# A change to a kernel

A Trainium2 kernel in raw Bass for eight cores. Each change is traced through the code before it is run; then its result is given, and at the end why.

## The inputs

From the reference program:

~~~python
kernel_name = 'mk_hybrid_d1_jaxref_1024_4c5985'
~~~

The reference program's inputs, by name, type and shape, before any split over the cores:

~~~text
L0_attn_a_x: float32 [8, 2048, 1024]
L0_attn_a_w_in: float32 [3072, 1024]
L0_attn_a_b_in: float32 [3072]
L0_attn_a_w_out: float32 [1024, 1024]
L0_attn_a_b_out: float32 [1024]
L0_attn_b_ln_g: float32 [1024]
L0_attn_b_ln_b: float32 [1024]
L0_attn_b_Wq: float32 [1024, 1024]
L0_attn_b_Wkv: float32 [1024, 128]
L0_attn_b_null_kv: float32 [2, 64]
L0_attn_b_null_attn_bias: float32 [16]
L0_attn_b_pb_w0: float32 [1, 1024]
L0_attn_b_pb_b0: float32 [1024]
L0_attn_b_pb_ln0_g: float32 [1024]
L0_attn_b_pb_ln0_b: float32 [1024]
L0_attn_b_pb_w1: float32 [1024, 1024]
L0_attn_b_pb_b1: float32 [1024]
L0_attn_b_pb_ln1_g: float32 [1024]
L0_attn_b_pb_ln1_b: float32 [1024]
L0_attn_b_pb_w2: float32 [1024, 16]
L0_attn_b_pb_b2: float32 [16]
L0_attn_b_Wo: float32 [1024, 1024]
L0_attn_b_out_ln_g: float32 [1024]
L0_attn_b_out_ln_b: float32 [1024]
L0_ffn_gate_W: float32 [1024, 8]
L0_ffn_W1: float32 [8, 1024, 512]
L0_ffn_b1: float32 [8, 512]
L0_ffn_W2: float32 [8, 512, 1024]
L0_ffn_b2: float32 [8, 1024]
L0_ffn_Ws1: float32 [1024, 512]
L0_ffn_bs1: float32 [512]
L0_ffn_Ws2: float32 [512, 1024]
L0_ffn_bs2: float32 [1024]
L0_ffn_route_scale: float32 []
~~~

## The kernel

This version passes the check below. Parts that the changes do not touch are left out, as marked.

~~~python
import contextlib
import numpy as np
import concourse.bass as bass
import concourse.mybir as mybir
from concourse.bass_utils import run_bass_kernel_spmd
F32 = mybir.dt.float32
BF16 = mybir.dt.bfloat16
AF = mybir.ActivationFunctionType
Alu = mybir.AluOpType
AX = mybir.AxisListType.X
NCORES = 8
L = 2048
D = 1024
NLT = 16
# ... lines 15 to 20 left out
TILE = [8 * (k % 3) + k // 3 for k in range(NTILE)]
NYS = 4096 + 128 * NCOL
def ts(i, n=128):
    return slice(i * n, (i + 1) * n)
def build_nc():
# ... lines 26 to 28 left out
    X = din("x", [L, D])
# ... lines 30 to 72 left out
    OUT = nc.dram_tensor("out", [L, D], F32, kind="ExternalOutput").ap()
    def dscr(name, shape, dtype=BF16):
        return nc.dram_tensor(name, shape, dtype, kind="Internal")
    WinT_b = dscr("winT_b", [24, 128, 8, 128]).ap()
    WoutT_b = dscr("woutT_b", [8, 128, 1024]).ap()
    W1_b = dscr("w1_b", [8, 128, 4, 8, 128]).ap()
    W2_b = dscr("w2_b", [8, 128, 4, 1024]).ap()
    Ws1_b = dscr("ws1_b", [128, 4, 8, 128]).ap()
    Ws2_b = dscr("ws2_b", [128, 4, 1024]).ap()
    XN = dscr("xn", [L, D]).ap()
    YS = dscr("ys", [NYS, D], F32).ap()
    TBLh = dscr("tbl", [NHEAD, TW])
    TBL = TBLh.ap()
    NBh = dscr("nullb", [NHEAD, 1], F32)
    stack = contextlib.ExitStack()
    sm = {n: stack.enter_context(nc.semaphore(n)) for n in (
        "a_exp", "a_oproj", "a_pj", "a_pjm", "a_qk", "a_ratio", "a_recip",
        "a_red", "a_res", "a_sum",
        "b_av", "b_bias_ev", "b_bias_mm", "b_bvrow", "b_exp", "b_flip",
        "b_kev", "b_lnd", "b_mul", "b_norm", "b_nullz", "b_onorm", "b_oproj",
        "b_proj", "b_qev", "b_qk", "b_rb", "b_rec", "b_res",
        "b_rstd", "b_sumsq", "b_var", "b_vev", "b_vlog",
        "b_vmm", "b_vones", "b_vrev", "b_wscaled", "c_ones", "c_rs",
        "d_cast", "d_const", "d_eb0",
        "d_ffn_cast", "d_nb", "d_out", "d_outln",
        "d_pbw1", "d_tbl", "d_wkv", "d_wo", "d_wq",
        "d_b2", "d_xn", "d_ws", "f_oh", "f_map", "f_xidx", "f_b1", "f_first", "f_gb",
        "f_gelu", "f_gext", "f_gl", "f_gsum", "f_gtr", "f_m", "f_rank",
        "f_res", "f_rt", "f_sgelu", "f_sig", "f_sres", "f_sw1", "f_sw2",
        "f_t", "f_tot", "f_totb", "f_w1", "f_w2", "f_widx", "f_xt", "f_yev",
        "ln_aggr", "ln_copy", "ln_log", "ln_norm", "ln_rstd", "ln_stats",
# ... lines 104 to 110 stand in the diff
    for n in (
        "d_w1", "d_w2", "d_xs",
    ):
        sm[n] = [stack.enter_context(nc.semaphore(f"{n}{i}"))
                 for i in range(3)]
    for n in ("d_ys", "d_yg"):
        sm[n] = [stack.enter_context(nc.semaphore(f"{n}{i}"))
                 for i in range(4)]
    sm["d_x"] = [stack.enter_context(nc.semaphore(f"d_x{i}"))
                 for i in range(4)]
    sm["d_win"] = [stack.enter_context(nc.semaphore(f"d_win{i}"))
                   for i in range(6)]
    sm["d_eb"] = [stack.enter_context(nc.semaphore(f"d_eb{i}r"))
                  for i in range(4)]
    def sbuf(name, shape, dtype):
        return stack.enter_context(nc.sbuf_tensor(name, shape, dtype))
    stream = sbuf("stream", [128, NLT, 1024], F32)
    xnT = sbuf("xnT", [128, 8, 2048], BF16)
    arA = sbuf("arA", [128, 24576], BF16)
    arB = sbuf("arB", [128, 8192], BF16)
    arC = sbuf("arC", [128, 10240], BF16)
    arD = sbuf("arD", [128, 6144], BF16)
    xn_tok = sbuf("xn_tok", [128, 2, 1024], BF16)
    ident = sbuf("identb", [128, 128], BF16)
    ident32f = sbuf("ident32f", [128, 128], F32)
    ones1 = sbuf("ones1", [1, 128], BF16)
    ones1f = sbuf("ones1f", [1, 128], F32)
    onesc = sbuf("onesc", [128, 1], BF16)
    cm8 = sbuf("cm8", [128, 1], F32)
    epsb = sbuf("epsb", [128, 1], F32)
    eps2b = sbuf("eps2b", [128, 1], F32)
    lnscr = sbuf("lnscr", [128, 12], F32)
    bnst = sbuf("bnst", [128, 4, 6], F32)
# ... lines 144 to 156 left out
    pbc = sbuf("pbc", [128, 6, 8], F32)
    pbb2c = sbuf("pbb2c", [16, 1], F32)
    lnb = sbuf("lnb", [128, 4, 16], F32)
    lnmv = sbuf("lnmv", [128, 16, 2], F32)
    onrm = lnb.ap().rearrange("p a b -> p (a b)").rearrange(
        "p (a b) -> p a b", b=4)
    Sa = sbuf("Sa", [128, 2, 64], F32)
    Ra = sbuf("Ra", [128, 2, 64], F32)
    bqk = sbuf("bqk", [128, 9], F32)
    gwt = sbuf("gwt", [128, 2, 16], F32)
    gext = sbuf("gext", [128, 16, 9], BF16)
    widx = sbuf("widx", [128, NTILE], mybir.dt.uint32)
    b1all = sbuf("b1all", [128, NTILE, 4], F32)
    routef = sbuf("routef", [128, 230], F32)
    routeb = sbuf("routeb", [128, 536], BF16)
    psA_h = stack.enter_context(nc.psum_tensor("psA", [128, 2048], F32))
    psB_h = stack.enter_context(nc.psum_tensor("psB", [128, 2048], F32))
    psA = psA_h.ap()
    psB = psB_h.ap()
    psA_bf = psA_h.ap().bitcast(BF16)
    psB_bf = psB_h.ap().bitcast(BF16)
    def cb(ar, off, shape):
        v = ar.ap()[:, off:off + int(np.prod(shape))]
        if len(shape) > 1:
            names = " ".join(f"d{i}" for i in range(len(shape)))
            v = v.rearrange(f"p ({names}) -> p {names}",
                            **{f"d{i}": s for i, s in enumerate(shape)})
        return v
    def cf(ar, off, shape):
        v = ar.ap().bitcast(F32)[:, off // 2:off // 2 + int(np.prod(shape))]
        if len(shape) > 1:
            names = " ".join(f"d{i}" for i in range(len(shape)))
            v = v.rearrange(f"p ({names}) -> p {names}",
                            **{f"d{i}": s for i, s in enumerate(shape)})
# ... lines 191 to 196 stand in the diff
    wrow = cb(arC, 0, [1024])[0:65, :]
    prow = cb(arC, 1024, [2048])[0:65, :]
    p0sq = [cb(arC, 3072, [512]), cb(arC, 3584, [512])]
    mtile = cb(arC, 4096, [512])
    rtile = cb(arC, 4608, [512])
    pmean = cf(arC, 5120, [512])
    pmsq = cf(arC, 6144, [512])
    pvar = cf(arC, 7168, [512])
    xn0 = cb(arD, 0, [4, 1024])
    onesf = cf(arD, 4096, [128])
    posc = cf(arD, 4352, [16])
    rcol = cf(arD, 4384, [6, 16])
    pco = cf(arD, 4576, [5, 8])
    pcs = cf(arD, 4656, [8])
    pc5 = cf(arD, 4672, [8])
    rowt = cb(arD, 4688, [48])
    rowst = cb(arD, 4736, [128])[0:48, :]
    w0T = cf(arD, 4864, [8])
    vT = cb(arA, 0, [8, 2048])
    qkb = cb(arA, 16384, [2, 2, 2048])
    woa = cb(arB, 0, [8, 1024])
    wring = cb(arC, 0, [6, 8, 128])
    esum = [cf(arC, 6144, [1024]), xn_tok.ap().rearrange(
        "p a c -> p (a c)").bitcast(F32)]
    swp = [cb(arB, 0, [3072]), cb(arB, 3072, [3072]), cb(arC, 0, [3072])]
    def qswap(p):
        return swp[2 if p == 7 else p % 2][:, 0:2048]
    def kswap(p):
        return swp[2 if p == 7 else p % 2][:, 2048:3072]
    escr = cb(arD, 0, [1024])
    RhT = cb(arD, 1024, [2, 128])[0:32, :, :]
# ... lines 228 to 245 left out
    xnTf = xnT.ap().rearrange("p a c -> p (a c)")
# ... lines 247 to 255 left out
    before, tbefore = routeb[:, 0:128], routeb[:, 128:256]
# ... lines 257 to 275 left out
    optT = xnT
# ... lines 277 to 313 left out
    def abank(u):
        return (psA[:, 0:1024], psA[:, 1024:2048], psB[:, 0:1024])[u % 3]
# ... lines 316 to 333 left out
    def sbank(n):
        return psA[:, (n % 2) * 1024:(n % 2) * 1024 + 1024].rearrange(
# ... lines 336 to 339 left out
    def ybank(lt):
        return (psA, psB)[lt % 4 // 2][:, ts(lt % 2, 1024)]
# ... lines 342 to 362 left out
    def ln_stats(v, st, lt):
        pa, g = lt % 2, (st - 1) * 16 + lt
        v.bn_stats(bnst[:, 2 * pa, :], stream[:, lt, 0:512])
        v.bn_stats(bnst[:, 2 * pa + 1, :],
                   stream[:, lt, 512:1024]).then_inc(sm["ln_stats"], 1)
        v.wait_ge(sm["ln_stats"], g + 1)
        v.bn_aggr(lnscr[:, 4 * pa:4 * pa + 2],
                  bnst[:, 2 * pa:2 * pa + 2, :].rearrange("p a b -> p (a b)")
                  ).then_inc(sm["ln_aggr"], 1)
    def ln_rstd(a, st, lt):
        pa, g = lt % 2, (st - 1) * 16 + lt
        a.wait_ge(sm["ln_aggr"], g + 1)
        if g >= 2:
            a.wait_ge(sm["ln_norm"], g + 15)
        a.activation(lnscr[:, 4 * pa + 2:4 * pa + 3],
                     lnscr[:, 4 * pa + 1:4 * pa + 2], AF.Ln,
                     bias=eps2b[:] if st == 2 else epsb[:],
                     scale=1.00001 if st == 2 else 1.0
                     ).then_inc(sm["ln_log"], 1)
        a.wait_ge(sm["ln_log"], g + 1)
        a.activation(lnscr[:, 4 * pa + 3:4 * pa + 4],
                     lnscr[:, 4 * pa + 2:4 * pa + 3], AF.Exp,
                     scale=-0.5).then_inc(sm["ln_rstd"], 1)
    def xrow(st, lt):
        if st == 0:
            return xn0[:, lt % 4, :]
        return xtok[:, lt, :] if st in FFN_LN else xn_tok[:, lt % 2, :]
    def ln_norm(v, st, lt):
        pa, g = lt % 2, (st - 1) * 16 + lt
        v.wait_ge(sm["ln_rstd"], g + 1)
        v.tensor_scalar(xrow(st, lt), stream[:, lt, :],
                        lnscr[:, 4 * pa:4 * pa + 1],
                        lnscr[:, 4 * pa + 3:4 * pa + 4],
                        op0=Alu.subtract, op1=Alu.mult
                        ).then_inc(sm["ln_norm"], 1)
    def ln_transpose(t, st, lt):
        base = 2048 + (lt % 2) * 1024
        t.wait_ge(sm["ln_norm"], st * 16 + lt + 1)
        for j in range(8):
            i = t.transpose(psB_bf[:, base + j * 128:base + (j + 1) * 128],
                            xrow(st, lt)[:, ts(j)], ident[:])
        i.then_inc(sm["ln_trans"], 1)
    def ln_copy(v, st, lt):
        base = 2048 + (lt % 2) * 1024
        v.wait_ge(sm["ln_trans"], st * 16 + lt + 1)
        v.tensor_copy(xnT[:, :, lt * 128:(lt + 1) * 128],
                      psB_bf[:, base:base + 1024].rearrange(
                          "p (a c) -> p a c", a=8)
                      ).then_inc(sm["ln_copy"], 1)
    def ln_vector(v, st, lts):
        ln_stats(v, st, lts[0])
        for i, lt in enumerate(lts):
            ln_norm(v, st, lt)
            if i + 1 < len(lts):
                ln_stats(v, st, lts[i + 1])
            ln_copy(v, st, lt)
    def sync_prog(e):
        for dst, src in [(w0T, PbW0T), (posc, PosC),
                         (binT[:], BinT), (b1T[:], B1T), (bs1T[:], Bs1T),
                         (rsb[:], RS), (lngT[:], LnG), (tb16[:, 2:3], NabC),
                         (pbc[:, 0, :], PbB0), (pbc[:, 1, :], PbL0G),
                         (pbc[:, 2, :], PbL0B), (pbc[:, 3, :], PbB1),
                         (pbc[:, 4, :], PbL1G), (pbc[:, 5, :], PbL1B),
                         (pbb2c[:], PbB2), (ident32f[:], Ident),
                         (routef[:], RouteF)]:
            e.dma_start(dst, src).then_inc(sm["d_const"], 16)
        e.wait_ge(sm["p_zero"], 1)
        e.wait_ge(sm["p_dve"], 11)
        for r in range(3):
# ... lines 432 to 437 stand in the diff
                e.wait_ge(sm["p_tbl"], 4)
            if 2 <= p < 7:
                e.wait_ge(sm["a_qk"], 64 * (p - 1))
            for h in range(2):
                own = slice(64 * h, 64 * h + 64)
                other = slice(64 - 64 * h, 128 - 64 * h)
                e.dma_start(qswap(p)[other, :], qkb[own, p % 2, 0, :]
                            ).then_inc(sm["d_swap"], 16)
            e.wait_ge(sm["a_pj"], A_INDEX[("proj", p, 7)] + 1)
            for h in range(2):
                own = slice(64 * h, 64 * h + 64)
                other = slice(64 - 64 * h, 128 - 64 * h)
                e.dma_start(kswap(p)[other, :].rearrange(
                    "p (a c) -> p a c", a=2),
                    qkb[own, p % 2, 1, :].rearrange(
                        "p (a b c) -> p a b c", a=2, b=2)[:, :, 1, :]
                    ).then_inc(sm["d_swap"], 16)
        sync_ffn(e, 0)
        e.wait_ge(sm["d_tbl"], 16)
        for i in range(4):
            e.wait_ge(sm["d_ys"][i], ys_loads(1, i) * 16)
        for i in range(4):
            sync_results(e, 0, i)
        e.dma_start(arA.ap()[:, EBASE:EBASE + 8192].rearrange(
            "p (h x) -> p h x", h=16),
            bass.AP(TBLh, 0, [[1, 128], [TW, 16], [1, 512]])
            ).then_inc(sm["d_eb0"], 16)
        for i in range(4, 2 * NLT):
            sync_results(e, 0, i)
        for g in range(8, NGEN):
# ... lines 468 to 476 left out
        for i in range(2 * NLT):
            sync_results(e, 1, i)
        e.wait_ge(sm["d_out"], NLT * 16)
    def sync_ffn(e, f):
# ... lines 481 to 484 left out
        for lt in range(NLT):
            e.wait_ge(sm["ln_norm"], FFN_LN[f] * 16 + lt + 1)
# ... lines 487 to 494 left out
    def gpsimd_prog(e):
        e.memset(wrow, 0.0)
        e.memset(prow, 0.0).then_inc(sm["p_zero"], 1)
        e.wait_ge(sm["p_zero"], 1)
        for r, src in enumerate([PbW0, B0R, OnesR]):
            e.dma_start(wrow[32 * r:32 * r + 1, :], src
# ... lines 501 to 506 left out
        e.dma_start(pbw1r.rearrange("p a b c -> p (a b c)"),
                    PbW1t.rearrange("p a b c -> p (a b c)")
                    ).then_inc(sm["d_pbw1"], 16)
        e.wait_ge(sm["p_texp"], 1)
        e.wait_ge(sm["p_mask"], 1)
        e.dma_start(TBL, tblsb).then_inc(sm["d_tbl"], 16)
        e.wait_ge(sm["p_max"], 3)
# ... lines 514 to 521 left out
    def gpsimd_attn_a(e):
# ... lines 523 to 526 left out
        e.wait_ge(sm["p_tbl"], 4)
# ... lines 528 to 608 left out
                    weights2(k + 2)
        results(NTILE - 1)
        if f == 0:
            gpsimd_bweights(e)
    def gpsimd_bweights(e):
        e.wait_ge(sm["f_sw2"], 16)
        e.dma_start(wq, Wqm.rearrange("a p c -> p a c")
                    ).then_inc(sm["d_wq"], 16)
        e.wait_ge(sm["f_w2"], 2 * NTILE)
        e.dma_start(wkk, Wkkt).then_inc(sm["d_wkv"], 16)
        e.dma_start(wv, Wvt).then_inc(sm["d_wkv"], 16)
    def gpsimd_attn_b(e):
        e.wait_ge(sm["b_qev"], 32)
        e.wait_ge(sm["b_vrev"], 4)
        e.wait_ge(sm["b_kev"], 4)
        e.dma_start(wores, WoM.rearrange("a p c -> p a c")
                    ).then_inc(sm["d_wo"], 16)
        e.dma_start(outg_b, OutLnG.broadcast_to([128, D])
                    ).then_inc(sm["d_outln"], 16)
        e.dma_start(outb_b, OutLnB.broadcast_to([128, D])
                    ).then_inc(sm["d_outln"], 16)
    def tensor_prog(e):
        e.wait_ge(sm["c_ones"], 1)
        e.matmul(psB[:, 0:1], ones1f[:], rsb[:], start=True, stop=True
                 ).then_inc(sm["p_pe"], 1)
        e.wait_ge(sm["c_rs"], 1)
        e.wait_ge(sm["p_dve"], 3)
        e.matmul(psB[:, 0:5], onesf, pcs[:, 0:5], start=True, stop=True
                 ).then_inc(sm["p_pe"], 1)
        e.wait_ge(sm["d_cast"], 176)
        e.wait_ge(sm["p_dve"], 10)
# ... lines 640 to 657 stand in the diff
        tensor_attn_a(e)
# ... lines 659 to 684 stand in the diff
                tensor_pos_stat(e, rc, fc - 2)
            if rc > 0 and fc % 2 == 1:
                tensor_first_ln(e, 4 * rc - 4 + fc // 2)
    def tensor_first_ln(e, lt):
        if lt >= 2:
            e.wait_ge(sm["ln_copy"], lt - 1)
# ... lines 691 to 699 stand in the diff
            e.wait_ge(sm["p_dve"], 11)
            if rc > 0:
                e.wait_ge(sm["p_post"], 3 * rc)
        e.wait_ge(sm["p_l1_ev"], rc * 8 + fc + 1)
        e.matmul(psB[:, 0:512], ones128, h0fp[rc % 2][:, fc, :],
                 start=(fc == 0), stop=(fc == 7))
        e.wait_ge(sm["p_sq"], rc * 8 + fc + 1)
        e.matmul(psB[:, 512:1024], ones128, p0sq[fc % 2],
                 start=(fc == 0), stop=(fc == 7)).then_inc(sm["p_stat"], 1)
    def tensor_attn_a(e):
        def job(kind, p, i, part=(0, 8)):
            k = A_INDEX[(kind, p, i)]
            ps = pjbank(k)
            if k >= 2 and part[0] == 0:
                e.wait_ge(sm["a_pj"], k - 1)
            if kind == "proj":
                j, lsub = 3 * p + i // 4, i % 4
                if part[0] == 0:
                    e.wait_ge(sm["d_win"][j % 6], (j // 6 + 1) * 16)
                for kk in range(*part):
                    mm = e.matmul(ps, wring[:, j % 6, kk, :],
                                  xnT[:, kk, ts(lsub, 512)],
                                  start=(kk == 0), stop=(kk == 7))
            elif kind == "ratio":
                e.wait_ge(sm["a_ratio"], p + 1)
                mm = e.transpose(ps[0:32, 0:128], Ra[:, p % 2, 0:32],
                                 ident32f[:])
            elif kind == "spread":
                e.wait_ge(sm["a_pj"], A_INDEX[("ratio", p, 0)] + 1)
                for q in range(4):
                    mm = e.matmul(ps[:, ts(q)], hsel[:, 4 * i + q, :],
# ... lines 731 to 741 left out
        e.wait_ge(sm["ln_copy"], 16)
        e.wait_ge(sm["p_tbl"], 4)
# ... lines 744 to 746 left out
        for v in range(256):
# ... lines 748 to 754 left out
            for h in range(2):
                if 2 * v + h >= 3:
                    e.wait_ge(sm["a_exp"], 2 * v + h - 2)
                own = slice(64 * h, 64 * h + 64)
                other = slice(64 - 64 * h, 128 - 64 * h)
# ... lines 760 to 770 left out
                elif jobs and jobs[0][0] == "out":
# ... lines 772 to 777 left out
        for lt in range(NLT):
            if lt % 4 == 0:
                e.wait_ge(sm["a_pj"], A_INDEX[("spread", 7, lt // 4)] + 1)
            for dc in range(2):
                n = lt * 2 + dc
                ps = (psA, psB)[n % 6 // 4][:, ts(n % 6 % 4, 512)]
# ... lines 784 to 794 left out
    def tensor_ffn(e, f):
        st = FFN_LN[f]
        def gate(lt):
            e.wait_ge(sm["ln_copy"], st * 16 + lt + 1)
            for k in range(8):
                mm = e.matmul(psB[:, ts(lt, 8)], xnT[:, k, ts(lt)],
                              gatesb[:, k, :], start=(k == 0), stop=(k == 7))
            mm.then_inc(sm["f_gl"], 1)
        def shared1(lc):
            for m in range(4):
                if lc > 0:
                    e.wait_ge(sm["f_sgelu"], f * 16 + lc * 4 - 3 + m)
                for k in range(8):
                    mm = e.matmul(psA[:, ts(m, 512)], ws1[:, m, k, :],
                                  xnT[:, k, ts(lc, 512)],
# ... lines 810 to 836 left out
        def first(j):
            e.wait_ge(sm["d_w1"][j % 3], slot_loads(f, j) * 16)
            e.wait_ge(sm["f_xt"], 2 * (f * NTILE + j) + 2)
            for m in range(4):
# ... lines 841 to 843 left out
                for k in range(8):
                    o = m * 1024 + k * 128
                    mm = e.matmul(psA[:, ts(m, 256)],
# ... lines 847 to 864 left out
        for lt in range(NLT):
# ... lines 866 to 868 left out
        gate(NLT - 1)
# ... lines 870 to 888 left out
        for lt in range(NLT):
# ... lines 890 to 910 left out
    def tensor_bproj(e, c, i):
# ... lines 912 to 918 left out
        for k in range(8):
            w = wkk[:, k, :] if i == 0 else wq[:, k, ts(i - 1)]
            mm = e.matmul(psA[:, ts(n % 4, 512)], w, xnT[:, k, ts(c, 512)],
                          start=(k == 0), stop=(k == 7))
        mm.then_inc(sm["b_proj"], 1)
    def tensor_bvalues(e, c):
        if c >= 1:
            e.wait_ge(sm["b_vev"], c)
        for j in range(4):
            for k in range(8):
                mm = e.matmul(psB[:, ts(j, 64)], xnT[:, k, ts(4 * c + j)],
# ... lines 930 to 937 left out
    def tensor_attn_b(e):
# ... lines 939 to 953 left out
        for lt in range(4):
# ... lines 955 to 957 left out
        for c in range(4):
            e.wait_ge(sm["ln_copy"], 32 + 4 * c + 4)
# ... lines 960 to 993 left out
                e.wait_ge(sm["b_exp"], n + 1)
            else:
                e.wait_ge(sm["b_mul"], r + 1)
            for h in range(2):
                if t is None:
                    mm = e.matmul(obank(g)[:, h, :], vnul[:, h, :],
                                  pnull[:, g % 2, :], start=False, stop=False)
                else:
                    a = lead(g, t)
                    mm = e.matmul(obank(g)[:, h, a:512], vA[:, t, :],
                                  pring[:, r % 4, h, a:512],
                                  start=first, stop=last)
            mm.then_inc(sm["b_av"], 1)
        for n in range(SLOT0[NGEN] + 3):
            if n < SLOT0[NGEN]:
                g, t, r = SLOTS[n]
                scores(g, n, t)
            if n >= 3:
                g, t, r = SLOTS[n - 3]
                values(g, n - 3, t, r)
        e.wait_ge(sm["d_wo"], 16)
        e.wait_ge(sm["b_exp"], SLOT0[NGEN])
        for lt in range(NLT):
            e.wait_ge(sm["b_norm"], (24, 24, NGEN - 1, NGEN)[min(lt, 3)])
            if lt >= 4:
                e.wait_ge(sm["b_onorm"], lt - 3)
            for i in range(8):
                for dc in range(2):
                    mm = e.matmul(ybank(lt)[:, ts(dc, 512)],
                                  optT[:, i, ts(lt)],
                                  wores[:, i, ts(dc, 512)],
# ... lines 1025 to 1033 stand in the diff
        e.activation(rcol[:, 2, :], rcol[:, 3, :], AF.Ln, bias=epsb[:],
                     scale=1.0).then_inc(sm["p_act"], 1)
# ... lines 1036 to 1083 stand in the diff
                     scale=1.0).then_inc(sm["p_texp"], 1)
        scalar_attn_a(e)
        scalar_ffn(e, 0)
        scalar_attn_b(e)
        scalar_ffn(e, 1)
        for lt in range(NLT):
            e.wait_ge(sm["f_res"], 16 + lt + 1)
            e.dma_start(OUT[ts(lt), :], stream[:, lt, :]
                        ).then_inc(sm["d_out"], 16)
    def scalar_pos_table(e, rc):
# ... lines 1094 to 1108 stand in the diff
            p, qt, half = v // 32, v // 2 % 16, v % 2
            col = half * 32 + h * 16 + qt
            e.wait_ge(sm["a_qk"], u + 1)
            if u % 64 == 0 and p >= 2:
                e.wait_ge(sm["a_ratio"], p - 1)
            if h == 0:
                if v >= 1:
                    e.wait_ge(sm["a_exp"], 2 * v - 1)
                e.activation(escr, abank(u), AF.Exp, bias=-CSTAB, scale=0.125,
                             accum_out=Sa[:, p % 2, col:col + 1]
                             ).then_inc(sm["a_exp"], 1)
            else:
                if v >= 2:
                    e.wait_ge(sm["a_red"], v - 1)
                e.activation(esum[v % 2], abank(u), AF.Exp, bias=-CSTAB,
                             scale=0.125).then_inc(sm["a_exp"], 1)
    def scalar_ffn(e, f):
        for lt in range(NLT):
            ln_rstd(e, FFN_LN[f], lt)
        e.wait_ge(sm["f_gl"], (f + 1) * 16)
        e.activation(rt[0].rearrange("p a b -> p (a b)"), psB[:, 0:128],
                     AF.Sigmoid).then_inc(sm["f_sig"], 1)
        for lc in range(4):
            for m in range(4):
                e.wait_ge(sm["f_sw1"], f * 16 + lc * 4 + m + 1)
                if lc >= 2:
                    e.wait_ge(sm["f_sw2"], f * 16 + (lc - 2) * 4 + 4)
                e.activation(hsh[:, lc % 2, m, :], psA[:, ts(m, 512)],
                             AF.Gelu, bias=bs1T[:, m:m + 1], scale=1.0
                             ).then_inc(sm["f_sgelu"], 1)
        e.wait_ge(sm["f_b1"], f + 1)
        for j in range(NTILE):
            for m in range(4):
# ... lines 1142 to 1144 left out
                e.activation(hd[:, j % 2, m, :], psA[:, ts(m, 256)], AF.Gelu,
                             bias=b1all[:, TILE[j], m:m + 1], scale=1.0
                             ).then_inc(sm["f_gelu"], 1)
    def scalar_attn_b(e):
        for lt in range(4):
            ln_rstd(e, 2, lt)
        e.wait_ge(sm["b_bias_ev"], 1)
        for c in range(4):
            for i in range(1, 9):
# ... lines 1154 to 1157 left out
                e.activation(qT[:, i - 1, ts(c, 512)], psA[:, ts(n % 4, 512)],
                             AF.Identity, bias=bqk[:, i - 1:i], scale=1.0
# ... lines 1160 to 1162 left out
        def reciprocals(g):
            e.wait_ge(sm["b_av"], SLOT0[g + 1])
            ob = obank(g).rearrange("p h x -> p (h x)")
            e.activation(lnden, ob[64:128, :], AF.Ln
# ... lines 1167 to 1170 left out
            e.activation(recip, lnden, AF.Exp, scale=-1.0
                         ).then_inc(sm["b_rec"], 1)
        for g in range(NGEN):
            p = g % 8
            for n, t, r in slots(g):
                e.wait_ge(sm["b_qk"], n + 1)
                if t is None:
                    if g >= 2:
                        e.wait_ge(sm["b_av"], SLOT0[g - 2] + 2)
                    e.activation(pnull[0:2, g % 2, :], sbank(n)[0:2, 0, :],
                                 AF.Exp, bias=nb2[:, p:p + 1], scale=0.125
                                 ).then_inc(sm["b_exp"], 1)
                else:
# ... lines 1184 to 1186 left out
                    e.activation(ering[:, r % 3, :, a:512],
                                 sbank(n)[:, :, a:512], AF.Exp, bias=-CSTAB,
                                 scale=0.125).then_inc(sm["b_exp"], 1)
# ... lines 1190 to 1192 left out
        def rstd(lt):
            e.wait_ge(sm["b_var"], 2 * lt + 2)
            e.activation(onrm[:, lt, 3:4], onrm[:, lt, 2:3], AF.Ln,
                         bias=epsb[:], scale=1.0).then_inc(sm["b_vlog"], 1)
            e.wait_ge(sm["b_vlog"], lt + 1)
            e.activation(onrm[:, lt, 2:3], onrm[:, lt, 3:4], AF.Exp,
                         scale=-0.5).then_inc(sm["b_rstd"], 1)
        for lt in range(NLT):
# ... lines 1201 to 1203 left out
            e.activation(biased[:, 0:1024], ybank(lt), AF.Identity,
                         scale=1.0 / 1024.0, accum_out=onrm[:, lt, 0:1]
# ... lines 1206 to 1208 left out
            e.activation(biased[:, 1024:2048], ybank(lt), AF.Square,
# ... lines 1210 to 1213 left out
        rstd(NLT - 1)
    def vector_prog(e):
        for t, val in [(ones1, 1.0), (onesc, 1.0), (cm8, -CSTAB),
                       (epsb, 1e-5), (eps2b, 1e-10)]:
# ... lines 1218 to 1223 left out
        b0T = pbc[:, 0, :]
# ... lines 1225 to 1231 left out
                        ).then_inc(sm["p_dve"], 1)
        e.memset(onesf, 1.0).then_inc(sm["p_dve"], 1)
        e.wait_ge(sm["p_pe"], 2)
        e.tensor_scalar(pc5[:, 0:5], psB[:, 0:5], 1.0 / 1024.0, None,
                        op0=Alu.mult)
        e.tensor_scalar(pc5[:, 5:6], psB[:, 1:2], 2.0 / 1024.0, None,
                        op0=Alu.mult).then_inc(sm["p_dve"], 1)
        e.wait_ge(sm["p_dve"], 4)
        e.tensor_scalar(rcol[:, 0, :], posc, pc5[:, 3:4], pc5[:, 4:5],
                        op0=Alu.mult, op1=Alu.add)
        e.tensor_scalar(rcol[:, 1, :], posc, pc5[:, 0:1], pc5[:, 5:6],
                        op0=Alu.mult, op1=Alu.add).then_inc(sm["p_dve"], 1)
        e.wait_ge(sm["p_dve"], 5)
        e.tensor_tensor(rcol[:, 2, :], rcol[:, 1, :], posc, Alu.mult)
        e.tensor_tensor(rcol[:, 5, :], rcol[:, 0, :], rcol[:, 0, :], Alu.mult
                        ).then_inc(sm["p_dve"], 1)
        e.wait_ge(sm["p_dve"], 6)
        e.tensor_scalar(rcol[:, 1, :], rcol[:, 2, :], pc5[:, 2:3], None,
                        op0=Alu.add).then_inc(sm["p_dve"], 1)
        e.wait_ge(sm["p_dve"], 7)
        e.tensor_tensor(rcol[:, 3, :], rcol[:, 1, :], rcol[:, 5, :],
                        Alu.subtract).then_inc(sm["p_dve"], 1)
        e.wait_ge(sm["p_dve"], 8)
        e.tensor_scalar(rcol[:, 3, :], rcol[:, 3, :], 0.0, None, op0=Alu.max
                        ).then_inc(sm["p_dve"], 1)
        e.wait_ge(sm["p_act"], 2)
        e.tensor_tensor(rowt[:, 0:16], posc, rcol[:, 4, :], Alu.mult)
        e.tensor_copy(rowt[:, 16:32], rcol[:, 4, :])
        e.scalar_tensor_tensor(rowt[:, 32:48], rcol[:, 0, :], -1.0,
                               rcol[:, 4, :], op0=Alu.mult, op1=Alu.mult
                               ).then_inc(sm["p_dve"], 1)
# ... lines 1263 to 1282 stand in the diff
        e.wait_ge(sm["p_max"], 1)
        e.tensor_scalar(tb16[:, 1:2], tb16[:, 0:1], -1.0, None, op0=Alu.mult
                        ).then_inc(sm["p_max"], 1)
        e.wait_ge(sm["p_max"], 2)
        e.tensor_scalar(tb16[:, 3:4], tb16[:, 2:3], tb16[:, 1:2], -CSTAB,
                        op0=Alu.add, op1=Alu.add).then_inc(sm["p_max"], 1)
        e.memset(tblsb[:, 0:127], 0.0)
        e.memset(tblsb[:, 2175:2176], 0.0).then_inc(sm["p_mask"], 1)
        vector_attn_a(e)
        vector_ffn(e, 0)
        vector_attn_b(e)
        vector_ffn(e, 1)
        for lt in range(NLT):
# ... lines 1296 to 1301 stand in the diff
                e.wait_ge(sm["p_silu1"], (rc - 2) * 8 + fc + 1)
            e.tensor_scalar(h0[:, fc, :],
                            psA[:, 1024 + (fc % 2) * 512:
# ... lines 1305 to 1317 stand in the diff
        e.tensor_scalar(mtile, psB[:, 0:512], 1.0 / 1024.0, None,
                        op0=Alu.mult).then_inc(sm["p_post"], 1)
        e.wait_ge(sm["p_post"], 3 * rc + 1)
        e.tensor_tensor(pmsq, pmean, pmean, Alu.mult).then_inc(sm["p_post"], 1)
        e.wait_ge(sm["p_post"], 3 * rc + 2)
        if rc > 0:
            e.wait_ge(sm["p_mrstd"], rc)
# ... lines 1325 to 1341 stand in the diff
            ps = pjbank(k)
            e.wait_ge(sm["a_pjm"], k + 1)
            if kind == "proj":
                j, lsub = 3 * p + i // 4, i % 4
                if j % 3 < 2 and p >= 2:
                    e.wait_ge(sm["a_qk"], (p - 1) * 64)
                dst = (vT[:, p, ts(lsub, 512)] if j % 3 == 2
                       else qkb[:, p % 2, j % 3, ts(lsub, 512)])
                o = e.tensor_scalar(dst, ps, binT[:, j:j + 1], None,
                                    op0=Alu.add)
            elif kind == "ratio":
                o = e.tensor_copy(RhT[:, p % 2, :], ps[0:32, 0:128])
            elif kind == "spread":
                dst = vT[:, p, ts(i, 512)]
                o = e.tensor_tensor(dst, dst, ps, Alu.mult)
            else:
                dst = stream[:, i // 2, ts(i % 2, 512)]
                o = e.scalar_tensor_tensor(dst, ps, 1.0, dst, op0=Alu.mult,
                                           op1=Alu.add)
            o.then_inc(sm["a_pj"], 1)
        e.wait_ge(sm["d_tbl"], 16)
        for kind, p, i in A_HEAD:
            job(kind, p, i)
        for v in range(256):
            p, qt, half = v // 32, v // 2 % 16, v % 2
            for kind, jp, i in a_jobs(v):
                job(kind, jp, i)
            col = half * 32 + 16 + qt
            e.wait_ge(sm["a_exp"], 2 * v + 2)
            e.tensor_reduce(Sa[:, p % 2, col:col + 1], esum[v % 2],
                            axis=AX, op=Alu.add).then_inc(sm["a_red"], 1)
# ... lines 1373 to 1385 left out
        for n in range(32):
            ps = (psA, psB)[n % 6 // 4][:, ts(n % 6 % 4, 512)]
            dst = stream[:, n // 2, ts(n % 2, 512)]
# ... lines 1389 to 1392 left out
    def vector_route(e, f):
# ... lines 1394 to 1445 left out
        done(e.tensor_scalar(phi, phi, 12582912.0, 12582912.0,
                             op0=Alu.add, op1=Alu.subtract))
# ... lines 1448 to 1509 left out
    def vector_ffn(e, f):
        ln_vector(e, FFN_LN[f], list(range(NLT)))
# ... lines 1512 to 1515 left out
        for lt in range(NLT):
            e.wait_ge(sm["f_sw2"], f * 16 + lt + 1)
            for dc in range(2):
                o = stream[:, lt, ts(dc, 512)]
# ... lines 1520 to 1549 left out
    def vector_combine(e, f, lt):
        for c in range(2):
# ... lines 1552 to 1555 left out
            op = e.scalar_tensor_tensor(
                stream[:, lt, :], yg[i % 4], gwt[:, c, lt:lt + 1],
                stream[:, lt, :], op0=Alu.mult, op1=Alu.add)
# ... lines 1559 to 1579 left out
    def vector_attn_b(e):
# ... lines 1581 to 1594 left out
        for lt in range(NLT):
            ln_norm(e, 2, lt)
            if lt + 1 < NLT:
# ... lines 1598 to 1606 left out
            ln_copy(e, 2, lt)
# ... lines 1608 to 1623 left out
        for g in range(NGEN):
# ... lines 1625 to 1627 left out
            for n, t, r in slots(g):
# ... lines 1629 to 1639 left out
                if g >= 1 and t == 3:
                    if 8 <= g < 8 + NLT:
                        o = stream[:, g - 8, :]
# ... lines 1643 to 1648 left out
        def variance(lt):
# ... lines 1650 to 1654 left out
            e.scalar_tensor_tensor(o[:, 2:3], o[:, 1:2], 1.0 / 1024.0,
                                   o[:, 3:4], op0=Alu.mult, op1=Alu.subtract
                                   ).then_inc(sm["b_var"], 1)
        for lt in range(NLT):
# ... lines 1659 to 1663 left out
            e.scalar_tensor_tensor(yw, ybank(lt), onrm[:, lt, 0:1], outg_b,
                                   op0=Alu.subtract, op1=Alu.mult
                                   ).then_inc(sm["b_onorm"], 1)
            if lt + 1 < NLT:
# ... lines 1668 to 1671 left out
            e.scalar_tensor_tensor(stream[:, lt, :], yw, onrm[:, lt, 2:3],
                                   stream[:, lt, :], op0=Alu.mult,
# ... lines 1674 to 1798 left out
~~~

## The check

Each version is built for the chip and then run in the instruction-level simulator with its race detector on. The run must end, and the outputs must be finite and agree with the reference within bounds. A version can fail by a data race, a semaphore race, a deadlock, NaN or inf, wrong values, a read of memory that it has not written, or a refusal by the build. The simulator fills memory that was never written with NaN and refuses most reads of bytes that still belong to an earlier tile.

## Change 1, to the kernel above

~~~diff
--- before.py
+++ after.py
@@ -104,7 +104,7 @@
         "ln_trans", "p_center", "p_l0", "p_l1",
         "p_l1_ev", "p_l2", "p_lnst",
         "p_act", "p_dve", "p_pe", "d_aw",
-        "p_mask", "p_max", "p_mlog", "p_mrstd", "p_norm", "p_post",
+        "p_lnag", "p_lnm", "p_mask", "p_max", "p_mlog", "p_mrstd", "p_norm", "p_post",
         "p_silu0", "p_silu1", "p_sq", "p_stat", "p_tbl", "p_texp", "p_zero",
         "d_prow", "d_swap",
     )}
@@ -191,6 +191,8 @@
         return v
     xh1 = cb(arA, 0, [2, 8, 512])
     pbw1r = cb(arA, 8192, [8, 8, 128])
+    def xh(rc):
+        return xnT[:, :, 1536:2048] if rc == 2 else xh1[:, rc % 2, :, :]
     tblsb = cb(arA, 16384, [TW])[0:16, :]
     tbl32 = cf(arA, 20480, [2048])[0:16, :]
     h0fp = [cb(arB, 0, [8, 512]), cb(arB, 4096, [8, 512])]
@@ -432,6 +434,10 @@
             e.dma_start(prow[32 * r:32 * r + 1, :],
                         rowst[16 * r:16 * r + 16, :]
                         ).then_inc(sm["d_prow"], 16)
+        e.wait_ge(sm["d_pbw1"], 16)
+        for lt in range(NLT):
+            e.dma_start(stream[:, lt, :], X[ts(lt), :]
+                        ).then_inc(sm["d_x"][lt // 4], 16)
         for p in range(8):
             e.wait_ge(sm["a_pj"], A_INDEX[("proj", p, 3)] + 1)
             if p == 0:
@@ -640,18 +646,15 @@
         e.transpose(psB_bf[0:48, 1024:1152], rowt, ident[:]
                     ).then_inc(sm["p_pe"], 1)
         e.wait_ge(sm["d_prow"], 48)
-        tensor_pos_l0(e, 0, range(8))
+        for fc in range(8):
+            tensor_pos_l0(e, 0, fc)
         e.wait_ge(sm["d_pbw1"], 16)
         for rc in range(4):
             tensor_pos_l1(e, rc)
+            tensor_pos_stat(e, rc, 6)
+            tensor_pos_stat(e, rc, 7)
             if rc > 0:
                 tensor_pos_l2(e, rc - 1)
-            if rc < 3:
-                tensor_pos_l0(e, rc + 1, range(0, 2))
-            tensor_pos_stat(e, rc, 6)
-            tensor_pos_stat(e, rc, 7)
-            if rc < 3:
-                tensor_pos_l0(e, rc + 1, range(2, 8))
         for lt in range(12, 16):
             tensor_first_ln(e, lt)
         tensor_pos_l2(e, 3)
@@ -659,26 +662,28 @@
         tensor_ffn(e, 0)
         tensor_attn_b(e)
         tensor_ffn(e, 1)
-    def tensor_pos_l0(e, rc, fcs):
-        if rc > 1:
+    def tensor_pos_l0(e, rc, fc):
+        n = rc * 8 + fc
+        if rc > 1 and fc == 0:
             e.wait_ge(sm["p_tbl"], rc - 1)
-        for fc in fcs:
-            n = rc * 8 + fc
-            if n >= 2:
-                e.wait_ge(sm["p_silu0"], n - 1)
-            e.matmul(psA[:, ts(fc % 2, 512)], wrow[:, ts(fc)],
-                     prow[:, ts(rc, 512)], start=True, stop=True
-                     ).then_inc(sm["p_l0"], 1)
+        if n >= 2:
+            e.wait_ge(sm["p_silu0"], n - 1)
+        e.matmul(psA[:, ts(fc % 2, 512)], wrow[:, ts(fc)],
+                 prow[:, ts(rc, 512)], start=True, stop=True
+                 ).then_inc(sm["p_l0"], 1)
     def tensor_pos_l1(e, rc):
-        e.wait_ge(sm["p_silu0"], rc * 8 + 8)
         for fc in range(8):
             n = rc * 8 + fc
+            if rc < 3:
+                tensor_pos_l0(e, rc + 1, fc)
+            if fc == 0:
+                e.wait_ge(sm["p_silu0"], rc * 8 + 8)
             if n >= 2:
                 e.wait_ge(sm["p_l1_ev"], n - 1)
             for k in range(8):
                 i = e.matmul(psA[:, 1024 + (fc % 2) * 512:
                                  1536 + (fc % 2) * 512],
-                             pbw1r[:, fc, k, :], xh1[:, rc % 2, k, :],
+                             pbw1r[:, fc, k, :], xh(rc)[:, k, :],
                              start=(k == 0), stop=(k == 7))
             i.then_inc(sm["p_l1"], 1)
             if fc >= 2:
@@ -691,9 +696,13 @@
         ln_transpose(e, 0, lt)
     def tensor_pos_l2(e, rc):
         e.wait_ge(sm["p_silu1"], rc * 8 + 8)
+        if rc < 2:
+            e.wait_ge(sm["p_silu0"], rc * 8 + 24)
+        elif rc == 2:
+            e.wait_ge(sm["p_silu0"], 32)
         for k in range(8):
             i = e.matmul(psA[0:16, 0:512], pbw2[:, k, :],
-                         xh1[:, rc % 2, k, :], start=(k == 0), stop=(k == 7))
+                         xh(rc)[:, k, :], start=(k == 0), stop=(k == 7))
         i.then_inc(sm["p_l2"], 1)
     def tensor_pos_stat(e, rc, fc):
         if fc == 0:
@@ -1025,9 +1034,6 @@
                                   start=(i == 0), stop=(i == 7))
             mm.then_inc(sm["b_oproj"], 1)
     def scalar_prog(e):
-        for lt in range(NLT):
-            e.dma_start(stream[:, lt, :], X[ts(lt), :]
-                        ).then_inc(sm["d_x"][lt // 4], 16)
         e.wait_ge(sm["d_const"], 17 * 16)
         e.wait_ge(sm["c_ones"], 1)
         e.wait_ge(sm["p_dve"], 9)
@@ -1036,48 +1042,30 @@
         e.wait_ge(sm["p_act"], 1)
         e.activation(rcol[:, 4, :], rcol[:, 2, :], AF.Exp, scale=-0.5
                      ).then_inc(sm["p_act"], 1)
-        scalar_pos_silu0(e, 0)
+        for fc in range(8):
+            scalar_pos_silu0(e, 0, fc)
         for rc in range(4):
-            h0 = h0fp[rc % 2]
+            if rc > 0:
+                scalar_pos_rstd(e, rc - 1)
             for fc in range(8):
+                if rc < 3:
+                    scalar_pos_silu0(e, rc + 1, fc)
+                if rc > 0:
+                    scalar_pos_silu1(e, rc - 1, fc)
                 e.wait_ge(sm["p_l1_ev"], rc * 8 + fc + 1)
                 if rc * 8 + fc >= 2:
                     e.wait_ge(sm["p_stat"], rc * 8 + fc - 1)
-                e.activation(p0sq[fc % 2], h0[:, fc, :], AF.Square
+                e.activation(p0sq[fc % 2], h0fp[rc % 2][:, fc, :], AF.Square
                              ).then_inc(sm["p_sq"], 1)
+                if rc > 0 and fc % 2 == 0:
+                    scalar_first_norm(e, 4 * rc - 4 + fc // 2)
             if rc > 0:
                 scalar_pos_table(e, rc - 1)
-            if rc == 0:
-                e.wait_ge(sm["p_lnst"], 17)
-                e.activation(lnb[:, 0, :], lnmv[:, :, 1], AF.Ln, bias=epsb[:],
-                             scale=1.0).then_inc(sm["p_act"], 1)
-                e.wait_ge(sm["p_act"], 3)
-                e.activation(lnb[:, 1, :], lnb[:, 0, :], AF.Exp, scale=-0.5
-                             ).then_inc(sm["p_act"], 1)
-            if rc < 3:
-                scalar_pos_silu0(e, rc + 1)
-            e.wait_ge(sm["p_lnst"], 18)
-            for lt in range(4 * rc, 4 * rc + 4):
-                if lt >= 4:
-                    e.wait_ge(sm["ln_trans"], lt - 3)
-                e.activation(xrow(0, lt), stream[:, lt, :], AF.Identity,
-                             bias=lnb[:, 2, lt:lt + 1],
-                             scale=lnb[:, 1, lt:lt + 1]
-                             ).then_inc(sm["ln_norm"], 1)
-            e.wait_ge(sm["p_post"], 3 * rc + 3)
-            if rc > 0:
-                e.wait_ge(sm["p_norm"], rc * 8)
-            e.activation(pvar, pvar, AF.Ln, bias=epsb[:], scale=1.0
-                         ).then_inc(sm["p_mlog"], 1)
-            e.wait_ge(sm["p_mlog"], rc + 1)
-            e.activation(rtile, pvar, AF.Exp, scale=-0.5
-                         ).then_inc(sm["p_mrstd"], 1)
-            for fc in range(8):
-                e.wait_ge(sm["p_norm"], rc * 8 + fc + 1)
-                e.activation(xh1[:, rc % 2, fc, :], h0[:, fc, :], AF.Silu,
-                             bias=pbc[:, 5, fc:fc + 1],
-                             scale=pbc[:, 4, fc:fc + 1]
-                             ).then_inc(sm["p_silu1"], 1)
+        scalar_pos_rstd(e, 3)
+        for fc in range(8):
+            scalar_pos_silu1(e, 3, fc)
+            if fc % 2 == 1:
+                scalar_first_norm(e, 12 + fc // 2)
         scalar_pos_table(e, 3)
         e.wait_ge(sm["p_max"], 2)
         e.activation(tblsb[:, 127:2175], tbl32, AF.Exp, bias=tb16[:, 1:2],
@@ -1094,15 +1082,41 @@
         e.wait_ge(sm["p_l2"], rc + 1)
         e.activation(tbl32[:, ts(rc, 512)], psA[0:16, 0:512], AF.Identity,
                      bias=pbb2c[0:16, :], scale=1.0).then_inc(sm["p_tbl"], 1)
-    def scalar_pos_silu0(e, rc):
-        if rc >= 2:
-            e.wait_ge(sm["p_l2"], rc - 1)
-        for fc in range(8):
-            e.wait_ge(sm["p_l0"], rc * 8 + fc + 1)
-            e.activation(xh1[:, rc % 2, fc, :], psA[:, ts(fc % 2, 512)],
-                         AF.Silu, bias=pbc[:, 2, fc:fc + 1],
-                         scale=pbc[:, 1, fc:fc + 1]
-                         ).then_inc(sm["p_silu0"], 1)
+    def scalar_pos_silu0(e, rc, fc):
+        if rc == 3 and fc == 0:
+            e.wait_ge(sm["p_l2"], 2)
+        e.wait_ge(sm["p_l0"], rc * 8 + fc + 1)
+        e.activation(xh(rc)[:, fc, :], psA[:, ts(fc % 2, 512)],
+                     AF.Silu, bias=pbc[:, 2, fc:fc + 1],
+                     scale=pbc[:, 1, fc:fc + 1]).then_inc(sm["p_silu0"], 1)
+    def scalar_pos_silu1(e, rc, fc):
+        e.wait_ge(sm["p_norm"], rc * 8 + fc + 1)
+        e.activation(xh(rc)[:, fc, :], h0fp[rc % 2][:, fc, :], AF.Silu,
+                     bias=pbc[:, 5, fc:fc + 1], scale=pbc[:, 4, fc:fc + 1]
+                     ).then_inc(sm["p_silu1"], 1)
+    def scalar_pos_rstd(e, rc):
+        g = slice(4 * rc, 4 * rc + 4)
+        e.wait_ge(sm["p_lnag"], rc + 1)
+        e.activation(lnb[:, 0, g], lnmv[:, g, 1], AF.Ln, bias=epsb[:],
+                     scale=1.0).then_inc(sm["p_act"], 1)
+        e.wait_ge(sm["p_post"], 3 * rc + 3)
+        if rc > 0:
+            e.wait_ge(sm["p_norm"], rc * 8)
+        e.activation(pvar, pvar, AF.Ln, bias=epsb[:], scale=1.0
+                     ).then_inc(sm["p_mlog"], 1)
+        e.wait_ge(sm["p_mlog"], rc + 1)
+        e.activation(rtile, pvar, AF.Exp, scale=-0.5
+                     ).then_inc(sm["p_mrstd"], 1)
+        e.wait_ge(sm["p_act"], 3 + 2 * rc)
+        e.activation(lnb[:, 1, g], lnb[:, 0, g], AF.Exp, scale=-0.5
+                     ).then_inc(sm["p_act"], 1)
+    def scalar_first_norm(e, lt):
+        e.wait_ge(sm["p_lnm"], lt // 4 + 1)
+        if lt >= 4:
+            e.wait_ge(sm["ln_trans"], lt - 3)
+        e.activation(xrow(0, lt), stream[:, lt, :], AF.Identity,
+                     bias=lnb[:, 2, lt:lt + 1], scale=lnb[:, 1, lt:lt + 1]
+                     ).then_inc(sm["ln_norm"], 1)
     def scalar_attn_a(e):
         for u in range(512):
             v, h = u // 2, u % 2
@@ -1263,20 +1277,13 @@
         e.wait_ge(sm["p_pe"], 3)
         e.tensor_copy(rowst, psB_bf[0:48, 1024:1152]
                       ).then_inc(sm["p_dve"], 1)
-        for lt in range(NLT):
-            pa = lt % 2
-            if lt % 4 == 0:
-                e.wait_ge(sm["d_x"][lt // 4], 64)
-            e.bn_stats(bnst[:, 2 * pa, :], stream[:, lt, 0:512])
-            e.bn_stats(bnst[:, 2 * pa + 1, :], stream[:, lt, 512:1024]
-                       ).then_inc(sm["p_lnst"], 1)
-            e.wait_ge(sm["p_lnst"], lt + 1)
-            i = e.bn_aggr(lnmv[:, lt, :],
-                          bnst[:, 2 * pa:2 * pa + 2, :]
-                          .rearrange("p a b -> p (a b)"))
-        i.then_inc(sm["p_lnst"], 1)
         for rc in range(4):
             vector_pos_mid(e, rc)
+        vector_pos_post(e, 3)
+        for fc in range(8):
+            vector_pos_norm(e, 3, fc)
+        for lt in range(12, 16):
+            ln_copy(e, 0, lt)
         e.wait_ge(sm["p_tbl"], 4)
         e.tensor_reduce(tb16[:, 0:1], tbl32, axis=AX, op=Alu.max
                         ).then_inc(sm["p_max"], 1)
@@ -1296,6 +1303,8 @@
             vector_combine(e, 1, lt)
     def vector_pos_mid(e, rc):
         h0 = h0fp[rc % 2]
+        if rc > 0:
+            vector_pos_post(e, rc - 1)
         for fc in range(8):
             e.wait_ge(sm["p_l1"], rc * 8 + fc + 1)
             if rc >= 2:
@@ -1305,13 +1314,25 @@
                                 1536 + (fc % 2) * 512],
                             pbc[:, 3, fc:fc + 1], None, op0=Alu.add
                             ).then_inc(sm["p_l1_ev"], 1)
-            if rc > 0 and fc % 2 == 1:
-                ln_copy(e, 0, 4 * rc - 4 + fc // 2)
-        if rc == 0:
-            e.wait_ge(sm["p_act"], 4)
-            e.scalar_tensor_tensor(lnb[:, 2, :], lnmv[:, :, 0], -1.0,
-                                   lnb[:, 1, :], op0=Alu.mult, op1=Alu.mult
-                                   ).then_inc(sm["p_lnst"], 1)
+            if rc > 0:
+                vector_pos_norm(e, rc - 1, fc)
+            if fc % 2 == 1:
+                vector_first_stats(e, 4 * rc + fc // 2)
+                if rc > 0:
+                    ln_copy(e, 0, 4 * rc - 4 + fc // 2)
+    def vector_first_stats(e, lt):
+        pa = lt % 2
+        if lt % 4 == 0:
+            e.wait_ge(sm["d_x"][lt // 4], 64)
+        e.bn_stats(bnst[:, 2 * pa, :], stream[:, lt, 0:512])
+        e.bn_stats(bnst[:, 2 * pa + 1, :], stream[:, lt, 512:1024]
+                   ).then_inc(sm["p_lnst"], 1)
+        e.wait_ge(sm["p_lnst"], lt + 1)
+        i = e.bn_aggr(lnmv[:, lt, :], bnst[:, 2 * pa:2 * pa + 2, :]
+                      .rearrange("p a b -> p (a b)"))
+        if lt % 4 == 3:
+            i.then_inc(sm["p_lnag"], 1)
+    def vector_pos_post(e, rc):
         e.wait_ge(sm["p_stat"], rc * 8 + 8)
         e.tensor_scalar(pmean, psB[:, 0:512], 1.0 / 1024.0, None,
                         op0=Alu.mult)
@@ -1325,17 +1346,19 @@
         e.scalar_tensor_tensor(pvar, psB[:, 512:1024], 1.0 / 1024.0, pmsq,
                                op0=Alu.mult, op1=Alu.subtract
                                ).then_inc(sm["p_post"], 1)
-        for fc in range(8):
-            e.tensor_tensor(h0[:, fc, :], h0[:, fc, :], mtile, Alu.subtract
-                            ).then_inc(sm["p_center"], 1)
-        if rc == 3:
-            for lt in range(12, 16):
-                ln_copy(e, 0, lt)
-        e.wait_ge(sm["p_mrstd"], rc + 1)
-        for fc in range(8):
-            e.wait_ge(sm["p_center"], rc * 8 + fc + 1)
-            e.tensor_tensor(h0[:, fc, :], h0[:, fc, :], rtile, Alu.mult
-                            ).then_inc(sm["p_norm"], 1)
+    def vector_pos_norm(e, rc, fc):
+        h0, g = h0fp[rc % 2], slice(4 * rc, 4 * rc + 4)
+        e.tensor_tensor(h0[:, fc, :], h0[:, fc, :], mtile, Alu.subtract
+                        ).then_inc(sm["p_center"], 1)
+        if fc == 0:
+            e.wait_ge(sm["p_mrstd"], rc + 1)
+            e.wait_ge(sm["p_act"], 4 + 2 * rc)
+            e.scalar_tensor_tensor(lnb[:, 2, g], lnmv[:, g, 0], -1.0,
+                                   lnb[:, 1, g], op0=Alu.mult, op1=Alu.mult
+                                   ).then_inc(sm["p_lnm"], 1)
+        e.wait_ge(sm["p_center"], rc * 8 + fc + 1)
+        e.tensor_tensor(h0[:, fc, :], h0[:, fc, :], rtile, Alu.mult
+                        ).then_inc(sm["p_norm"], 1)
     def vector_attn_a(e):
         def job(kind, p, i):
             k = A_INDEX[(kind, p, i)]
~~~

### Trace

1. The diff, hunk by hunk.
- Semaphores `p_lnag` and `p_lnm` are added.
- `xh(rc)` is added: `xh1[:, rc % 2]` in arA for rc 0, 1, 3, and xnT columns 1536:2048 for rc 2.
- `sync_prog`: the 16 loads of X into `stream` move here, behind `d_pbw1`. They still count on `d_x[lt // 4]`.
- `tensor_prog`: the rc loop becomes l1(rc), stat 6, stat 7, then l2(rc-1). The explicit l0(rc+1) calls are gone.
- `tensor_pos_l0` takes one fc. `tensor_pos_l1` now calls l0(rc+1, fc) in its fc loop. Banks: psA 0 and 1 for l0, 2 and 3 for l1.
- `tensor_pos_l2` gains `p_silu0` waits and reads `xh(rc)`. It writes psA[0:16, 0:512].
- `scalar_prog`: the X loads leave. silu0(rc+1), silu1(rc-1), Square and the first norms are interleaved.
- New ACT helpers `scalar_pos_silu1`, `scalar_pos_rstd` and `scalar_first_norm` touch lnb, pvar, rtile, xn0 and `p_act`.
- `vector_prog`: the up-front statistics loop leaves. `vector_first_stats` replaces it, and `vector_pos_post` and `vector_pos_norm` are added, with a tail for rc 3.

2. Moved loads. Before: ACT issued `e.dma_start(stream[:, lt, :], X[ts(lt), :])`. After: SP does, behind `e.wait_ge(sm["d_pbw1"], 16)`. Could SP be held for ever here? `d_pbw1` is raised by the gpsimd DMA of `pbw1r`, and PE waits for the same value before its rc loop. The first reader of stream, `vector_first_stats`, waits `d_x[lt // 4]` for 64, which is four loads of 16. All four loads must land in full for 64, so the count is exact. Closed.

3. PE, l0 of rc 0. `for fc in range(8): tensor_pos_l0(e, 0, fc)` has n = 0..7. From n = 2 it waits `p_silu0` for n-1, so the silu two back has read the same bank. ACT runs `scalar_pos_silu0(e, 0, fc)` for fc 0..7, each waiting `p_l0` for fc+1. There are 8 increments on each side, and this drains.

4. PE, rc = 0 in `tensor_pos_l1`. At fc = 0 it calls l0(1, 0): n = 8, waits `p_silu0` 7, and writes bank 0 after silu0(0, 6) has read it. Then it waits `p_silu0` 8 and runs l1(0, 0) on `xh(0)`. At fc = 4, l0(1, 4) has n = 12 and waits 11, that is silu0(1, 2), and afterwards stat(0, 2) needs `p_sq` 3. ACT at fc = 2 does silu0(1, 2), then waits `p_l1_ev` 3 and `p_stat` 1, then raises `p_sq` to 3. PE has issued stat(0, 0) at its fc = 2, so ACT is not held. At fc = 7, ACT's Square waits `p_stat` 6, met by stat(0, 5) in PE's fc = 7. Then stats 6 and 7 raise `p_stat` to 8. Phase rc 0 drains.

5. DVE, rc = 0. `vector_pos_mid(e, 0)` evacuates l1(0, fc) and at odd fc runs `vector_first_stats` for lt 0..3. `p_lnst` reaches 4, and `p_lnag` reaches 1 after lt 3. The old waits for `p_lnst` 17 and 18 leave together with the increments that fed them. In rc 1, `vector_pos_post(e, 0)` waits `p_stat` 8, which step 4 gives, and `p_post` reaches 3.

6. ACT at rc = 1 starts with `scalar_pos_rstd(e, 0)`: `p_lnag` 1 is met, Ln raises `p_act` to 3, `p_post` 3 is met, and rtile raises `p_mrstd` to 1. `p_act` 3 equals 3 + 2*0, so the Exp runs and `p_act` is 4. DVE's `4 + 2 * rc` is 4. The counts agree. ACT then enters fc = 0: `rc < 3`, so silu0(2, 0) waits `p_l0` for 2*8+0+1 = 17.

7. PE at rc = 1. `p_l0` stands at 16 (8 from rc 0 and 8 from rc 1). `tensor_pos_l1(e, 1)`, fc = 0, first runs `tensor_pos_l0(e, rc + 1, fc)`, so the parameter is rc = 2, fc = 0. The lines `if rc > 1 and fc == 0:` and `e.wait_ge(sm["p_tbl"], rc - 1)` make PE wait for `p_tbl` 1. Who raises it, and can that come before this point?

8. `p_tbl` is raised in `scalar_pos_table`, by the Identity into `tbl32[:, ts(rc, 512)]`, after `e.wait_ge(sm["p_l2"], rc + 1)`. For the first increment that is `p_l2` 1. The sole matmul that raises `p_l2` is the end of `tensor_pos_l2`. Its first call is `tensor_pos_l2(e, rc - 1)` at rc = 1, which stands after `tensor_pos_l1(e, 1)` and stats 6 and 7 in the same PE program. No l2 is issued at rc = 0, because of `if rc > 0`.

9. Could some other increment satisfy `p_tbl`? The table is written in four parts, and the consumers (`tensor_attn_a`, `gpsimd_attn_a`, `sync_prog`, `vector_prog`) wait for exactly 4, which the four calls of `scalar_pos_table` supply. The ACT program around the position phase is printed in full. There the first call, `scalar_pos_table(e, 0)`, stands after the whole fc loop of rc = 1, behind silu0(2, 0), which itself waits for the l0(2, 0) that PE has not issued. ACT is therefore stuck too.

10. Could PE pass the wait in another way? The Trainium skill's TensorE page says only LDWEIGHTS is pulled ahead and matmuls stay in program order, and a wait sits in PE's own instruction stream, so l2(0) cannot overtake it. The order before the change was l1(1), l2(0), then l0(2): there `p_tbl` 1 followed l2(0). Hoisting l0(rc+1) into l1(rc) put the wait ahead of its own producer, for `rc + 1 = 2` and again for 3.

11. The cycle in values: PE waits `p_tbl` 1 with `p_l2` at 0. ACT waits `p_l0` 17 with it at 16. DVE at mid(1), fc = 0 waits `p_l1` 9 with it at 8. SP, after its loads, waits for `a_pj`, which PE's later attention feeds. No engine can move.

12. Remaining places, briefly. `xh(2)` in xnT columns 1536:2048 meets `ln_copy` of lt 12..15. Those copies wait `ln_trans`, raised by transposes that PE issues after l2(2), and PE completes in program order, so that closes. `xh(3)` reuses `xh1[:, 1]` after `p_l2` 2, which covers the l2(1) read, but in PE order l2(1) follows the l1(2) that holds l0(3, 0), while silu0(3, 0) waits for `p_l2` 2 inside ACT's rc = 2. PE in l1(2) would then need `p_silu0` for l0(3, 2), n = 26, waiting 25. That increment is silu0(3, 0), which waits for l2(1), placed after l1(2). This is a second circular wait, met later than the first.

13. Weighing. The rc 0 phase shows no unordered access in the printed lines: bank reuse is held by `p_silu0` and `p_l1_ev`, and `stream` by `d_x`. The wait in step 7 stops PE on every schedule, at the first l0 of chunk 2. The second circle in step 12 is never reached. The forecast is a deadlock, with PE on `p_tbl` and ACT on `p_l0`.

Verdict before the run: it deadlocks (chance of passing: 3 in 100).

### Result

The version deadlocked.

~~~text
DeadlockException: Deadlock detected!
simulate(): machine quiescent with 5 timeline(s) still parked — deadlock:
  Core 0: ACT waits for PE, PE waits for ACT.
  Core 0: ACT is stuck at I-15936 (EventSemaphore, just before kernel.py:1089): p_l0 (Sem191) is 16 and must be >= 17. PE I-192 (Matmult, kernel.py:671) would add 1, but comes 2 instructions after I-190, where PE is stuck; 15 more instructions would add to it.
  Core 0: PE is stuck at I-190 (EventSemaphore, just before kernel.py:671): p_tbl (Sem212) is 0 and must be >= 1. ACT I-16001 (Activation, kernel.py:1083) would add 1, but comes 65 instructions after I-15936, where ACT is stuck; 3 more instructions would add to it.
  Core 0: PL is stuck at I-20053 (EventSemaphore, just before kernel.py:518): p_texp (Sem213) is 0 and must be >= 1. ACT I-16185 (Activation, kernel.py:1071) would add 1, but comes 249 instructions after I-15936, where ACT is stuck.
  Core 0: DVE is stuck at I-11851 (EventSemaphore, just before kernel.py:1312): p_l1 (Sem192) is 8 and must be >= 9. PE I-202 (Matmult, kernel.py:684) would add 1, but comes 12 instructions after I-190, where PE is stuck; 23 more instructions would add to it.
  Core 0: SP is stuck at I-20702 (EventSemaphore, just before kernel.py:450): a_pj (Sem102) is 0 and must be >= 4. DVE I-12140 (TensorScalarPtr, kernel.py:1373) would add 1, but comes 289 instructions after I-11851, where DVE is stuck; 159 more instructions would add to it.
~~~

## Trying a fix

Steps 7 to 11 found it: PE's `p_tbl` is 0, needs 1; ACT's `p_l0` is 16, needs 17. Chunk `rc` needs only `rc - 2` tables now. Step 12's circle shares the slip: `xh(3)` must take `xh(0)`'s buffer, free at `p_l2` 1.

~~~diff
--- before.py
+++ after.py
@@ -193,5 +193,5 @@
     pbw1r = cb(arA, 8192, [8, 8, 128])
     def xh(rc):
-        return xnT[:, :, 1536:2048] if rc == 2 else xh1[:, rc % 2, :, :]
+        return xnT[:, :, 1536:2048] if rc == 2 else xh1[:, rc % 3, :, :]
     tblsb = cb(arA, 16384, [TW])[0:16, :]
     tbl32 = cf(arA, 20480, [2048])[0:16, :]
@@ -665,6 +665,6 @@
     def tensor_pos_l0(e, rc, fc):
         n = rc * 8 + fc
-        if rc > 1 and fc == 0:
-            e.wait_ge(sm["p_tbl"], rc - 1)
+        if rc > 2 and fc == 0:
+            e.wait_ge(sm["p_tbl"], rc - 2)
         if n >= 2:
             e.wait_ge(sm["p_silu0"], n - 1)
@@ -1085,5 +1085,5 @@
     def scalar_pos_silu0(e, rc, fc):
         if rc == 3 and fc == 0:
-            e.wait_ge(sm["p_l2"], 2)
+            e.wait_ge(sm["p_l2"], 1)
         e.wait_ge(sm["p_l0"], rc * 8 + fc + 1)
         e.activation(xh(rc)[:, fc, :], psA[:, ts(fc % 2, 512)],
~~~

l0(2) needs no table, because no l2 has yet written bank 0. l0(3) waits for `p_tbl` 1, which follows l2(0) before PE's rc = 2. Chunks 1, 2 and 3 then hold three different buffers. l2(2) meets table(1) through `p_silu1` 24, later in ACT's order, as l2(3) already met table(2). The main risk is a use of xnT or stream in left-out lines. A pass is likely. Chance of passing: 88 in 100.

The patched version passed the check.

The pass confirms that both circles are gone and that the three hunks work together; no run tested one of them alone, and the patched version was not run on a chip. The patch cures the order of the waits and keeps the interleaving, and gives up no overlap the change set out to add. The `p_l2` 1 wait now repeats one that `scalar_pos_table(e, 0)` makes earlier on ACT. "Three different buffers" holds: slot 1, xnT's columns, slot 0.

## Why change 1 failed

A wait must not stand in its engine's program ahead of work that its producer needs. The code's own waits give the rule: PE takes its program in order, and the table's increment on ACT needs an l2 further down PE's program.

In the starting kernel the same wait stood after `tensor_pos_l2(e, rc - 1)`, so the matmuls its producer needs were already issued. It guards bank 0 of psA, which l2 and l0 share.

A chip would hang too: the cycle is in the code's waits, and the Trainium skill's page on debugging hangs names unsatisfiable semaphore waits as a cause.

The trace in hindsight. The forecast of a deadlock was right. Steps 7 and 8 decided it, and step 11's values hold. Step 12's second circle recounts correctly too. The failing run did not reach it, because the first circle came earlier, and the patched version lacks it. The pass also exercised step 12's reuse of xnT columns 1536:2048, which the patched version keeps.

To carry over. When an instruction is hoisted earlier in its engine's program, check that each wait travelling with it has a producer that does not depend on an instruction of that engine now behind it; relaxing that wait then calls for recounting the bank and buffer reuse it protected.
